# A change to a kernel

A Trainium2 kernel in Tile for eight cores. Each change is traced through the code before it is run; then its result is given, and at the end why.

## The inputs

From the reference program:

~~~python
kernel_name = 'mk_audio_tower_d1_tok_audfeat256_r4_fd2af5'
~~~

The reference program's inputs, by name, type and shape, before any split over the cores:

~~~text
x: bfloat16 [32, 750, 64]
L0_tok_w: bfloat16 [5, 1, 64]
L0_tok_b: bfloat16 [64]
L0_tok_gamma: bfloat16 [64]
L0_tok_beta: bfloat16 [64]
L0_tok_alpha: bfloat16 [64]
L0_attn_f_in_w: bfloat16 [256, 64]
L0_attn_f_conv_w: bfloat16 [128, 4]
L0_attn_f_conv_b: bfloat16 [128]
L0_attn_f_xproj_w: bfloat16 [48, 128]
L0_attn_f_dt_w: bfloat16 [128, 16]
L0_attn_f_dt_b: bfloat16 [128]
L0_attn_f_A_log: bfloat16 [128, 16]
L0_attn_f_D: bfloat16 [128]
L0_attn_f_out_w: bfloat16 [64, 128]
L0_attn_b_in_w: bfloat16 [256, 64]
L0_attn_b_conv_w: bfloat16 [128, 4]
L0_attn_b_conv_b: bfloat16 [128]
L0_attn_b_xproj_w: bfloat16 [48, 128]
L0_attn_b_dt_w: bfloat16 [128, 16]
L0_attn_b_dt_b: bfloat16 [128]
L0_attn_b_A_log: bfloat16 [128, 16]
L0_attn_b_D: bfloat16 [128]
L0_attn_b_out_w: bfloat16 [64, 128]
L0_ffn_gate_w: bfloat16 [64, 8]
L0_ffn_gate_b: bfloat16 [8]
L0_ffn_W1: bfloat16 [8, 64, 128]
L0_ffn_b1: bfloat16 [8, 128]
L0_ffn_W2: bfloat16 [8, 128, 64]
L0_ffn_b2: bfloat16 [8, 64]
~~~

## The kernel

This version passes the check below.

~~~python
import itertools
import concourse.bass as bass
import concourse.tile as tile
from concourse import mybir
from concourse.replica_groups import get_cc_xor_peer_info
BF = mybir.dt.bfloat16
F32 = mybir.dt.float32
ACT = mybir.ActivationFunctionType
ALU = mybir.AluOpType
PSUM = bass.MemoryType.PSUM
DRAM = bass.MemoryType.DRAM
T = 375
K = 188
TP = 2 * K
R = 192
NB = 4
NG = 4
NS = 16
E = 8
P4 = 94
def input_shard_spec():
    return {"x": (("core_a", "core_b", "hbm"), None, None)}
def kernel(tc, ins, outs):
    nc = tc.nc
    out = outs[0]
    with tc.tile_pool(name="cst", bufs=1) as cst, \
            tc.tile_pool(name="wk", bufs=2) as wk, \
            tc.tile_pool(name="it", bufs=2) as it, \
            tc.tile_pool(name="dr", bufs=1, space=DRAM) as dr, \
            tc.tile_pool(name="pg", bufs=3, space=PSUM) as pg, \
            tc.tile_pool(name="pb", bufs=3, space=PSUM) as pb, \
            tc.tile_pool(name="py", bufs=2, space=PSUM) as py:
        Kern(nc, tc, ins, out, cst, wk, it, dr, pg, pb, py).run()
def flat(ap):
    n = len(ap.shape)
    names = " ".join("abcdefg"[: n - 1])
    return ap.rearrange("p %s -> p (%s)" % (names, names)) if n > 2 else ap
class Kern:
    def __init__(self, nc, tc, ins, out, cst, wk, it, dr, pg, pb, py):
        self.__dict__.update(locals())
    def gps(self, shape, dt=F32):
        return self.pg.tile(shape, dt, name="g", tag="g")
    def exp_table(self):
        self.nc.scalar.preload_act_table_set("natural_log_exp_and_others")
    def setup(self):
        nc, cst, ins = self.nc, self.cst, self.ins
        V = nc.vector
        self.xr = [cst.tile([125, 2, 6 * 64], BF, name="xr%d" % i) for i in range(2)]
        def load_x(eng, i):
            eng.dma_start(self.xr[i][:],
                          ins["x"][2 * i:2 * i + 2, :, :].rearrange("b (p j) c -> p b (j c)", j=6))
        def row(ap):
            return ap.rearrange("(o c) -> o c", o=1)
        idf = cst.tile([128, 128], F32, name="idf")
        nc.gpsimd.memset(idf[:], 0.0)
        nc.gpsimd.affine_select(out=idf[:], in_=idf[:], compare_op=ALU.not_equal, fill=1.0, base=0,
                                pattern=[[-1, 128]], channel_multiplier=1)
        load_x(nc.sync, 0)
        self.prow = cst.tile([9, 64], BF, name="prow")
        nc.scalar.dma_start(self.prow[0:5, :], ins["L0_tok_w"][:, 0, :])
        for r, nm in enumerate(("b", "gamma", "beta", "alpha")):
            (nc.scalar if r % 2 else nc.sync).dma_start(self.prow[5 + r:6 + r, :], row(ins["L0_tok_" + nm][:]))
        self.inw, self.cw, self.al, self.xp, self.dtw, self.ow, self.vrow = {}, {}, {}, {}, {}, {}, {}
        for d in ("f", "b"):
            pre = "L0_attn_%s_" % d
            e1, e2 = (nc.sync, nc.gpsimd) if d == "f" else (nc.sync, nc.sync)
            self.inw[d] = cst.tile([128, 2, 64], BF, name="inw" + d)
            self.cw[d] = cst.tile([128, 4], BF, name="cw" + d)
            self.xp[d] = cst.tile([48, 128], BF, name="xp" + d)
            self.dtw[d] = cst.tile([128, 16], BF, name="dtw" + d)
            self.vrow[d] = cst.tile([3, 128], BF, name="vrow" + d)
            self.al[d] = cst.tile([128, 16], BF, name="al" + d)
            self.ow[d] = cst.tile([64, 128], BF, name="ow" + d)
            e1.dma_start(self.inw[d][:], ins[pre + "in_w"][:, :].rearrange("(s p) c -> p s c", p=128))
            e2.dma_start(self.cw[d][:], ins[pre + "conv_w"][:, :])
            for r, nm in enumerate(("conv_b", "dt_b", "D")):
                (e1 if r == 1 else e2).dma_start(self.vrow[d][r:r + 1, :], row(ins[pre + nm][:]))
            e1.dma_start(self.xp[d][:], ins[pre + "xproj_w"][:, :])
            e2.dma_start(self.dtw[d][:], ins[pre + "dt_w"][:, :])
            e2.dma_start(self.al[d][:], ins[pre + "A_log"][:, :])
            e1.dma_start(self.ow[d][:], ins[pre + "out_w"][:, :])
            if d == "f":
                load_x(nc.sync, 1)
        self.w1 = cst.tile([128, E, 128], BF, name="w1")
        self.gw = cst.tile([128, 2, E], BF, name="gw")
        V.memset(self.gw[:], 0.0)
        for s in range(2):
            nc.sync.dma_start(self.w1[64 * s:64 * s + 64, :, :], ins["L0_ffn_W1"][:, :, :].rearrange("e c h -> c e h"))
            nc.sync.dma_start(self.gw[64 * s:64 * s + 64, s, :], ins["L0_ffn_gate_w"][:, :])
        self.b1 = cst.tile([E, 128], BF, name="b1")
        nc.sync.dma_start(self.b1[:], ins["L0_ffn_b1"][:, :])
        self.w2 = cst.tile([128, E, 64], BF, name="w2")
        nc.sync.dma_start(self.w2[:], ins["L0_ffn_W2"][:, :, :].rearrange("e h c -> h e c"))
        self.b2 = cst.tile([64, 2, 256], BF, name="b2")
        nc.gpsimd.memset(self.b2[:], 0.0)
        for i in range(4):
            for b in range(2):
                r = (2 * i + b) * E
                nc.sync.dma_start(self.b2[r:r + E, b, 64 * i:64 * i + 64], ins["L0_ffn_b2"][:, :])
        self.gb = cst.tile([P4, E], BF, name="gb")
        nc.sync.dma_start(self.gb[:], ins["L0_ffn_gate_b"][:].partition_broadcast(P4))
        self.bof = cst.tile([128, 128], F32, name="bof")
        V.memset(self.bof[:], 0.0)
        V.memset(self.bof[0:64, 0:64], -1.0 / 64)
        V.memset(self.bof[64:128, 64:128], -1.0 / 64)
        self.ones = cst.tile([128, TP], BF, name="ones")
        V.memset(self.ones[:], 1.0)
        self.zero = cst.tile([128, 256], BF, name="zero")
        V.memset(self.zero[:], 0.0)
        self.eps3 = cst.tile([128, 1], F32, name="eps3")
        V.memset(self.eps3[:], 1e-3)
        self.eps5 = cst.tile([128, 1], F32, name="eps5")
        V.memset(self.eps5[:], 1e-5)
        self.exp_table()
        self.xT = [cst.tile([128, 756], BF, name="xT%d" % i) for i in range(2)]
        self.h = [cst.tile([128, TP], BF, name="h%d" % i) for i in range(2)]
        self.xn = [cst.tile([128, 384], BF, name="xn%d" % i) for i in range(2)]
        for i in range(2):
            V.memset(self.xT[i][:, 0:1], 0.0)
            V.memset(self.xT[i][:, 751:756], 0.0)
            V.memset(self.h[i][:, T:TP], 0.0)
            V.memset(self.xn[i][:, 0:3], 0.0)
            V.memset(self.xn[i][:, 3 + TP:], 0.0)
        self.idb = cst.tile([128, 128], BF, name="idb")
        V.tensor_copy(self.idb[:], idf[:])
        self.junk = self.pb.tile([128, TP], F32, name="junk", tag="pbt")
        self.warm(11)
        self.blk = {0: self.gather(0)}
        pp = self.gps([128, 16])
        prow2 = cst.tile([9, 2, 64], BF, name="prow2")
        V.tensor_copy(prow2[:], self.prow[:].rearrange("r (o c) -> r o c", o=1).broadcast_to([9, 2, 64]))
        nc.tensor.matmul(pp[:, 0:9], flat(prow2[:]), self.idb[0:9, 0:9], start=True, stop=True)
        self.pc = cst.tile([128, 9], F32, name="pc")
        V.tensor_copy(self.pc[:], pp[:, 0:9])
        self.dg = cst.tile([128, 6, 128], BF, name="dg")
        for k in range(6):
            V.tensor_scalar_mul(self.dg[:, k, :], self.idb[:], self.pc[:, k:k + 1])
        self.oma = cst.tile([128, 1], F32, name="oma")
        self.bob = cst.tile([128, 128], BF, name="bob")
        self.cen = cst.tile([128, 128], BF, name="cen")
        self.idf = idf
    def setup_g(self):
        V = self.nc.vector
        V.tensor_scalar(self.oma[:], self.pc[:, 8:9], -1.0, 1.0, ALU.mult, ALU.add)
        yield
        V.tensor_scalar_mul(self.bob[:], self.bof[:], -1.0)
        yield
        V.tensor_add(self.cen[:], self.idf[:], self.bof[:])
        yield
    def buffers(self):
        cst, G = self.cst, self.nc.gpsimd
        self.dtu = [cst.tile([128, 2, 2, R], BF, name="dtu%d" % i) for i in range(4)]
        self.stg = [cst.tile([16, 5 * 2 * R], BF, name="stg%d" % i) for i in range(2)]
        self.apair = [cst.tile([128, NG, 2, R], F32, name="apair%d" % i) for i in range(3)]
        self.afl = [cst.tile([128, NG, 2, 2, R], BF, name="afl%d" % i) for i in range(3)]
        self.hs = [cst.tile([128, NG * 2 * R + 4], BF, name="hs%d" % i) for i in range(2)]
        for t in self.stg:
            G.memset(t[:], 0.0)
        for t in self.dtu + self.apair + self.afl:
            G.memset(t[:][..., 0:2], 0.0)
            G.memset(t[:][..., 2 + K:], 0.0)
        for t in self.hs:
            G.memset(t[:, 0:4], 0.0)
            G.memset(t[:, NG * 2 * R:], 0.0)
    def warm(self, n):
        for _ in range(n):
            self.nc.tensor.matmul(self.junk[:], self.zero[:, 0:128], self.ones[:, 0:TP], start=True, stop=True)
    def wps(self, shape, dt=F32):
        return self.py.tile(shape, dt, name="wps", tag="y")
    def weights_g(self, d):
        nc, cst = self.nc, self.cst
        W = self.W[d] = {}
        cwf = cst.tile([128, 4], F32, name="cwf" + d)
        nc.vector.tensor_copy(cwf[:], self.cw[d][:])
        A = W["A"] = cst.tile([128, 16], F32, name="A" + d)
        nc.scalar.activation(A[:], self.al[d][:], ACT.Exp)
        wt = cst.tile([128, 5, 2, 64], BF, name="wt" + d)
        for j in range(4):
            nc.vector.tensor_scalar_mul(
                wt[:, j, :, :], self.inw[d][:, 0:1, :].broadcast_to([128, 2, 64]), cwf[:, j:j + 1])
            yield
        nc.vector.tensor_copy(wt[:, 4, :, :], self.inw[d][:, 1:2, :].broadcast_to([128, 2, 64]))
        ps = self.wps([128, 5, 128], BF)
        for j in range(5):
            nc.tensor.transpose(ps[:, j, :], flat(wt[:, j, :, :]), self.idb[:])
        ps2 = W["ps2"] = self.wps([128, 512], BF)
        nc.tensor.transpose(ps2[:, 0:48], self.xp[d][:], self.idb[0:48, 0:48])
        nc.tensor.transpose(ps2[0:16, 128:256], self.dtw[d][:], self.idb[:])
        nc.tensor.transpose(ps2[:, 384:387], self.vrow[d][:], self.idb[0:3, 0:3])
        yield
        nc.vector.tensor_scalar_mul(A[:], A[:], -1.0)
        yield
        dtT = cst.tile([16, 128], BF, name="dtT" + d)
        nc.vector.tensor_copy(dtT[:], ps2[0:16, 128:256])
        ps3 = self.wps([128, 128])
        nc.tensor.matmul(ps3[:], self.xp[d][0:16, :], dtT[:], start=True, stop=True)
        yield
        wT = W["wT"] = cst.tile([128, 5, 128], BF, name="wT" + d)
        nc.vector.tensor_copy(wT[:], ps[:])
        yield
        vc = W["vc"] = cst.tile([128, 3], F32, name="vc" + d)
        nc.vector.tensor_copy(vc[:], ps2[:, 384:387])
        W["cb"], W["db"] = vc[:, 0:1], vc[:, 1:2]
        xpT = W["xpT"] = cst.tile([128, 48], BF, name="xpT" + d)
        nc.vector.tensor_copy(xpT[:], ps2[:, 0:48])
        yield
        wd = W["wd"] = cst.tile([128, 128], BF, name="wd" + d)
        nc.vector.tensor_copy(wd[:], ps3[:])
        yield
    def late_weights_g(self):
        nc, cst = self.nc, self.cst
        for d in "fb":
            W = self.W[d]
            dd = W["dd"] = cst.tile([128, 128], BF, name="dd" + d)
            nc.vector.tensor_scalar_mul(dd[:], self.idb[:], W["vc"][:, 2:3])
            yield
        for d in "fb":
            W = self.W[d]
            ps = self.gps([128, 64], BF)
            nc.tensor.transpose(ps[:], self.ow[d][:], self.idb[0:64, 0:64])
            ps3 = self.gps([128, 64])
            nc.tensor.matmul(ps3[:], self.ow[d][:], self.cen[0:64, 0:64], start=True, stop=True)
            cow = cst.tile([128, 3, 64], BF, name="cow" + d)
            nc.gpsimd.memset(cow[:], 0.0)
            W["cow"] = flat(cow[:])
            yield 2
            owT = W["owT"] = cst.tile([128, 64], BF, name="owT" + d)
            nc.vector.tensor_scalar_mul(owT[:], ps[:], 0.5)
            nc.vector.tensor_scalar_mul(cow[:, 1, :], ps3[:], 0.5)
            yield
        pb1 = self.gps([128, E], BF)
        nc.tensor.transpose(pb1[:], self.b1[:], self.idb[0:E, 0:E])
        yield 2
        self.b1c = cst.tile([128, E], F32, name="b1c")
        nc.vector.tensor_copy(self.b1c[:], pb1[:])
    def gather(self, bp):
        blk = self.wk.tile([125, 6, 2, 64], BF, name="blk", bufs=1)
        self.nc.vector.tensor_copy(blk[:], self.xr[bp][:].rearrange("p b (j c) -> p j b c", j=6))
        return blk
    def front_g(self, bp):
        nc, wk = self.nc, self.wk
        xT, h, xn = self.xT[bp], self.h[bp], self.xn[bp]
        xTv = xT[:, 1:751].rearrange("c (p j) -> c j p", j=6)
        blk = self.blk.pop(bp, None)
        if blk is None:
            blk = self.gather(bp)
            yield
        pts = []
        for g in range(2):
            ps = self.gps([128, 3, 128])
            for j in range(3):
                nc.tensor.matmul(ps[:, j, 0:125], flat(blk[:, 3 * g + j, :, :]), self.idb[0:125, 0:125],
                                 start=True, stop=True)
            pts.append(ps)
        yield 2
        nc.scalar.activation(xTv[:, 3:6, :], pts[1][:, :, 0:125], ACT.Copy)
        nc.vector.tensor_copy(xTv[:, 0:3, :], pts[0][:, :, 0:125])
        yield 2
        pc = self.gps([128, TP])
        for k in range(5):
            rhs = xT[:, k:k + 752].rearrange("c (k q two) -> c q k two", q=2, two=2)[:, :, :, 0]
            nc.tensor.matmul(pc[:].rearrange("c (q k) -> c q k", q=2), self.dg[:, k, :], rhs,
                             start=(k == 0), stop=False)
        nc.tensor.matmul(pc[:], self.dg[:, 5, :], self.ones[:], start=False, stop=True)
        yield 3
        st = wk.tile([128, 6], F32, name="st")
        nc.vector.bn_stats(st[:], pc[:, 0:T])
        mv = wk.tile([128, 4], F32, name="mv")
        nc.vector.bn_aggr(mv[:, 0:2], st[:])
        yield
        nc.vector.scalar_tensor_tensor(mv[:, 1:2], mv[:, 0:1], mv[:, 0:1], mv[:, 1:2], ALU.mult, ALU.add)
        pm = self.gps([128, 4])
        nc.tensor.matmul(pm[:, 0:2], self.bof[:], mv[:, 0:2], start=True, stop=True)
        yield 2
        gm = wk.tile([128, 10], F32, name="gm")
        nc.vector.tensor_copy(gm[:, 0:2], pm[:, 0:2])
        nc.vector.scalar_tensor_tensor(gm[:, 3:4], gm[:, 0:1], gm[:, 0:1], gm[:, 1:2], ALU.mult, ALU.add)
        nc.scalar.activation(gm[:, 4:5], gm[:, 3:4], ACT.Ln, bias=self.eps3[:], scale=-1.0)
        nc.scalar.activation(gm[:, 5:6], gm[:, 4:5], ACT.Exp, scale=-0.5)
        yield 2
        nc.vector.tensor_mul(gm[:, 6:7], gm[:, 5:6], self.pc[:, 6:7])
        nc.vector.scalar_tensor_tensor(gm[:, 7:8], gm[:, 0:1], gm[:, 6:7], self.pc[:, 7:8], ALU.mult, ALU.add)
        rl = wk.tile([128, TP], F32, name="rl", tag="rl", bufs=1)
        nc.scalar.activation(rl[:, 0:T], pc[:, 0:T], ACT.Relu, bias=gm[:, 7:8], scale=gm[:, 6:7])
        nc.vector.tensor_scalar_mul(gm[:, 8:10], gm[:, 6:8], self.pc[:, 8:9])
        a1 = wk.tile([128, TP], F32, name="a1", tag="a1", bufs=1)
        nc.vector.tensor_scalar(a1[:, 0:T], pc[:, 0:T], gm[:, 8:9], gm[:, 9:10], ALU.mult, ALU.add)
        yield 2
        nc.vector.scalar_tensor_tensor(h[:, 0:T], rl[:, 0:T], self.oma[:], a1[:, 0:T], ALU.mult, ALU.add)
        ph = self.gps([128, TP])
        nc.tensor.matmul(ph[:], self.cen[:], h[:], start=True, stop=True)
        rs = self.rstd(ph)
        yield 4
        nc.vector.tensor_mul(xn[:, 3:3 + TP].rearrange("c (k q) -> c q k", q=2),
                             ph[:].rearrange("c (q k) -> c q k", q=2),
                             rs[:].rearrange("c (q k) -> c q k", q=2))
        yield
    def rstd(self, ph):
        nc, wk = self.nc, self.wk
        sq = wk.tile([128, TP], BF, name="sq", bufs=1)
        nc.scalar.activation(sq[:], ph[:], ACT.Square)
        pq = self.gps([128, TP])
        if self.k < 0:
            self.warm(1)
        nc.tensor.matmul(pq[:], self.bob[:], sq[:], start=True, stop=True)
        lv = wk.tile([128, TP], F32, name="lv", tag="rl", bufs=1)
        nc.scalar.activation(lv[:], pq[:], ACT.Ln, bias=self.eps5[:])
        rs = wk.tile([128, TP], F32, name="rs", tag="a1", bufs=1)
        nc.scalar.activation(rs[:], lv[:], ACT.Exp, scale=-0.5)
        return rs
    def mov(self, u, b, off):
        v = self.xn[u["bp"]][64 * b:64 * b + 64, off:off + TP]
        return v.rearrange("c (k q) -> c q k", q=2)
    def proj_u(self, u, b):
        nc, w = self.nc, u["w"]
        if b == 0:
            u["U"] = self.wk.tile([128, 2, TP], BF, name="U", bufs=3)
        hb = slice(64 * b, 64 * b + 64)
        pu = self.gps([128, 2, K])
        for j in range(4):
            off = j if u["fwd"] else 6 - j
            nc.tensor.matmul(pu[:], w["wT"][hb, j, :], self.mov(u, b, off), start=(j == 0), stop=(j == 3))
        nc.scalar.activation(u["U"][:, b, :], flat(pu[:]), ACT.Silu, bias=w["cb"])
    def proj_z(self, u, b):
        nc, w = self.nc, u["w"]
        if b == 0:
            u["Z"] = self.cst.tile([128, 2, TP], BF, name="Z%d" % u["u"])
        hb = slice(64 * b, 64 * b + 64)
        pz = self.gps([128, 2, K])
        nc.tensor.matmul(pz[:], w["wT"][hb, 4, :], self.mov(u, b, 3), start=True, stop=True)
        nc.scalar.activation(u["Z"][:, b, :], flat(pz[:]), ACT.Silu)
    def delta(self, u, b):
        nc, cst, w, U, fwd = self.nc, self.cst, u["w"], u["U"], u["fwd"]
        if b == 0:
            u["dl"] = self.wk.tile([128, 2, 2, K], F32, name="dl", bufs=3)
        pd = self.gps([128, TP])
        nc.tensor.matmul(pd[:], w["wd"][:], U[:, b, :], start=True, stop=True)
        src = pd[:].rearrange("c (q k) -> c q k", q=2)
        if not fwd:
            src = src[:, ::-1, :]
        nc.scalar.activation(u["dl"][:, :, b, :], src, ACT.Softplus, bias=w["db"])
    def bc_rows(self, u, x, b, alloc=None):
        nc, w, U, fwd = self.nc, u["w"], u["U"], u["fwd"]
        stg = self.stg[u["u"] % 2]
        p = (alloc or self.gps)([16, 2, K])
        nc.tensor.matmul(flat(p[:]), w["xpT"][:, 16 + 16 * x:32 + 16 * x], U[:, b, :], start=True, stop=True)
        o = x * 4 * R + b * R + 2
        pitch = 2 * R + (0 if x == 0 else (1 if fwd else -1))
        dst = stg[:, o:o + 2 * pitch].rearrange("n (s f) -> n s f", s=2)[:, :, 0:K]
        return lambda: nc.vector.tensor_copy(dst, p[:] if fwd else p[:, ::-1, :])
    def bc_store(self, u, x):
        if x == 0:
            u["sc"] = self.dr.tile([2, NS, 4 * R], BF, name="sc%d" % u["u"])
        self.nc.sync.dma_start(u["sc"][x], self.stg[u["u"] % 2][:, x * 4 * R:(x + 1) * 4 * R])
        u["stored", x] = True
        for k in u.get(("wanted", x), ()):
            self.load(k, x)
    def side_engine(self, u):
        return self.nc.gpsimd if u["u"] else self.nc.vector
    def gate_sum(self, u):
        dl = u["dl"]
        u["dp"] = self.wk.tile([128, 2, K], F32, name="dp", bufs=3)
        self.side_engine(u).tensor_add(u["dp"][:], dl[:, 0, :, :], dl[:, 1, :, :])
    def gate_mul(self, u, b):
        nc, dl, U, fwd = self.nc, u["dl"], u["U"], u["fwd"]
        dtu = u["dtu"] = self.dtu[u["u"]]
        uv = U[:, b, :].rearrange("c (q k) -> c q k", q=2)
        if not fwd:
            uv = uv[:, ::-1, :]
        eng = self.side_engine(u)
        eng.tensor_mul(dtu[:, :, b, 2:2 + K], dl[:, :, b, :], uv)
        if not fwd:
            eng.memset(dtu[:, 0, b, 2 + K - 1:2 + K], 0.0)
    def gate_cb(self, u):
        stg = self.stg[u["u"] % 2]
        v = stg[:, 0:8 * R].rearrange("n (x s b r) -> n x s b r", x=2, s=2, b=2)
        u["CB"] = self.wk.tile([16, 2, K], BF, name="CB", bufs=2)
        self.side_engine(u).tensor_mul(u["CB"][:], v[:, 0, 0, :, 2:2 + K], v[:, 1, 0, :, 2:2 + K])
    def prep_g(self, units, zs):
        while self.tick % 8 != 1:
            yield
        self.hold = True
        jobs = [(self.proj_u, u, b) for u in units for b in range(2)]
        jobs += [(self.proj_z, u, b) for u in zs for b in range(2)]
        yield from self.paced(jobs, 2)
        yield from self.paced([(self.delta, u, b) for u in units for b in range(2)], 1)
        self.exp_table()
        self.hold = False
        for u in units:
            yield from self.rows_g(u)
    def rows_g(self, u):
        for x in range(2):
            cps = [self.bc_rows(u, x, b) for b in range(2)]
            if x == 0:
                self.gate_sum(u)
                self.gate_mul(u, 0)
            else:
                self.gate_mul(u, 1)
            yield 3
            for c in cps:
                c()
                yield
            self.bc_store(u, x)
        self.gate_cb(u)
        yield
    @staticmethod
    def paced(jobs, lead):
        for i, (f, *a) in enumerate(jobs):
            f(*a)
            if i == 1:
                yield lead
            elif i % 2:
                yield
    def open_unit(self, u, b):
        nc, w, U = self.nc, u["w"], u["U"]
        pcb = self.gps([128, K])
        nc.tensor.matmul(pcb[:], self.ones[0:16, 0:128], u["CB"][:, b, :], start=True, stop=True)
        y = self.py.tile([128, 2, K], F32, name="y", tag="y")
        uv = U[:, b, :].rearrange("c (q k) -> c q k", q=2)
        if not u["fwd"]:
            uv = uv[:, ::-1, :]
        nc.tensor.matmul(y[:], w["dd"][:], uv, start=True, stop=False)
        u.setdefault("y", []).append(y)
        def own():
            cd = self.wk.tile([128, K], BF, name="cd")
            nc.vector.tensor_mul(cd[:], pcb[:], u["dtu"][:, 0, b, 2:2 + K])
            nc.tensor.matmul(y[:, 0, :], self.idb[:], cd[:], start=False, stop=False)
        return own
    def close_unit(self, u, b):
        yz = u["Z"][:, b, :].rearrange("c (q k) -> c q k", q=2)
        yv = u["y"][b][:] if u["fwd"] else u["y"][b][:, ::-1, :]
        self.nc.vector.tensor_mul(yz, yv, yz)
    def exp_chunk(self, k, n):
        nc = self.nc
        u, g = self.us[k // 4], k % 4
        ap, af, A = self.apair[k % 3], self.afl[k % 3], u["w"]["A"]
        s = A[:, NG * g + n:NG * g + n + 1]
        nc.scalar.activation(af[:, n, :, :, 2:2 + K], u["dl"][:], ACT.Exp, scale=s)
        nc.scalar.activation(ap[:, n, :, 2:2 + K], u["dp"][:], ACT.Exp, scale=s)
    def load(self, k, x, n0=0):
        if k >= 16:
            return
        u, g = self.us[k // 4], k % 4
        if ("stored", x) not in u:
            u.setdefault(("wanted", x), []).append(k)
            return
        t = self.it.tile([128, NG, 2, 2 * R], BF, name="BC"[x] + "t")
        self.BC[x][k] = t
        src = u["sc"][x, NG * g + n0:NG * g + NG].rearrange("n f -> (n f)")
        self.nc.sync.dma_start(t[:, n0:].rearrange("p n s f -> p (n s f)"), src.partition_broadcast(128))
    def inputs(self, k):
        if k >= 16:
            return
        u = self.us[k // 4]
        bt = self.bt[k] = self.it.tile([128, NG, 2, 2 * R], BF, name="bt")
        if k == 0:
            return
        dv = u["dtu"][:].rearrange("p s b (o r) -> p o (s b r)", o=1).broadcast_to([128, NG, 4 * R])
        self.nc.gpsimd.tensor_tensor(bt[:].rearrange("p n s f -> p n (s f)"), dv,
                                     self.BC[0][k][:].rearrange("p n s f -> p n (s f)"), ALU.mult)
    def spread(self, n):
        ps = []
        for s in range(2):
            p = self.pb.tile([128, 2 * R], F32, name="spread", tag="pbt")
            self.nc.tensor.matmul(p[:], self.idb[0:16, n:n + 1].broadcast_to([16, 128]),
                                  self.stg[0][:, s * 2 * R:(s + 1) * 2 * R], start=True, stop=True)
            ps.append(p)
        return ps
    def inputs_first(self, n, ps):
        nc, u, bt = self.nc, self.us[0], self.bt[0]
        for s in range(2):
            nc.vector.tensor_tensor(bt[:, n, s, :], u["dtu"][:, s].rearrange("p b r -> p (b r)"), ps[s][:], ALU.mult)
    def inputs_rest(self):
        u, h = self.us[0], slice(2, NG)
        dv = u["dtu"][:].rearrange("p s b (o r) -> p o (s b r)", o=1).broadcast_to([128, 2, 4 * R])
        self.nc.gpsimd.tensor_tensor(self.bt[0][:, h].rearrange("p n s f -> p n (s f)"), dv,
                                     self.BC[0][0][:, h].rearrange("p n s f -> p n (s f)"), ALU.mult)
    def first_step(self, k, ns=None):
        if ns is None:
            ns = slice(0, NG)
        if k not in self.t1:
            self.t1[k] = self.it.tile([128, NG, 2 * R], BF, name="t1")
        self.nc.vector.tensor_tensor(self.t1[k][:, ns, :], self.afl[k % 3][:, ns, 1].rearrange("p n b r -> p n (b r)"),
                                     self.bt[k][:, ns, 0, :], ALU.mult)
    def keep_clock(self, u, b):
        nc = self.nc
        nc.tensor.matmul(flat(u["y"][b][:]), self.zero[:, 0:128], self.ones[:], start=False, stop=False)
    def order(self, k):
        return list(range(NG)) if self.us[k // 4]["fwd"] else list(range(NG - 1, -1, -1))
    def add(self, k, n):
        nc = self.nc
        p = self.pbt[k, n] = self.pb.tile([128, 2 * R], F32, name="pbt", tag="pbt")
        nc.tensor.matmul(p[:], self.idb[:], self.bt[k][:, n, 1, :], start=True, stop=False)
        nc.tensor.matmul(p[:], self.idb[:], self.t1[k][:, n, :], start=False, stop=True)
    def scan(self, k, n):
        nc, p = self.nc, self.pbt[k, n]
        hs, apf = self.hs[k % 2], flat(self.apair[k % 3][:])
        o = 2 + n * 2 * R
        a = apf[:, n * 2 * R:(n + 1) * 2 * R]
        if self.us[k // 4]["fwd"]:
            nc.vector.tensor_tensor_scan(hs[:, o + 1:o + 1 + 2 * R], a, p[:], 0.0, ALU.mult, ALU.add)
        else:
            nc.vector.tensor_tensor_scan(hs[:, o - 1:o - 1 + 2 * R][:, ::-1], a[:, ::-1], p[:, ::-1],
                                         0.0, ALU.mult, ALU.add)
    def outputs(self, k, part):
        nc, it = self.nc, self.it
        u, g = self.us[k // 4], k % 4
        hv = self.hs[k % 2][:, 2:2 + NG * 2 * R].rearrange("p (n f) -> p n f", n=NG)
        Ct = self.BC[1][k]
        V = nc.vector
        if part == 0:
            self.q = it.tile([128, NG, 2 * R], BF, name="q", bufs=1)
            V.tensor_tensor(self.q[:], self.afl[k % 3][:, :, 0].rearrange("p n b r -> p n (b r)"), hv, ALU.mult)
            self.q_done = k
            return
        s = 2 - part
        if part == 1:
            self.pr = it.tile([128, 2, NG, 2, R], BF, name="pr")
        pr = self.pr
        V.tensor_tensor(pr[:, s].rearrange("p n b r -> p n (b r)"), hv if s else self.q[:], Ct[:, :, s, :], ALU.mult)
        o = 2 if s == 0 else (3 if u["fwd"] else 1)
        last = g == NS // NG - 1 and s == 0
        for b in range(2):
            self.keep_clock(u, b)
            for n in range(NG):
                nc.tensor.matmul(u["y"][b][:, s, :], self.idb[:], pr[:, s, n, b, o:o + K],
                                 start=False, stop=last and n == NG - 1)
    @staticmethod
    def tok(ap, i):
        o = (i % 2) * K + i // 2
        return ap[:, o:o + 2 * P4 - 1:2]
    def ffn_g(self, bp):
        nc, wk, tok = self.nc, self.wk, self.tok
        us, h, fin = self.us[2 * bp:2 * bp + 2], self.h[bp], self.fin
        tail = bp == 1
        yield 4
        ph = self.gps([128, TP])
        nc.tensor.matmul(ph[:], self.cen[:], h[:], start=True, stop=False)
        for b in range(2):
            for n, u in enumerate(us):
                cow = u["w"]["cow"]
                nc.tensor.matmul(ph[:], cow[:, 64:192] if b == 0 else cow[:, 0:128], u["Z"][:, b, :],
                                 start=False, stop=(n == 1 and b == 1))
        rs = self.rstd(ph)
        yield 5
        x2 = wk.tile([128, TP], BF, name="x2", bufs=1)
        nc.vector.tensor_mul(x2[:], ph[:], rs[:])
        G8 = [P4, 8, E]
        pl = self.gps(G8)
        for i in range(4):
            nc.tensor.matmul(pl[:, 2 * i:2 * i + 2, :], tok(x2, i), flat(self.gw[:]), start=True, stop=True)
        gs, po = [[], []], {}
        def expert(b, e):
            hb = slice(64 * b, 64 * b + 64)
            if tail:
                p1 = self.pb.tile([128, TP], F32, name="p1", tag="pbt")
            else:
                p1 = self.gps([128, TP])
            nc.tensor.matmul(p1[:], self.w1[hb, e, :], x2[hb, :], start=True, stop=True)
            ge = wk.tile([128, TP], BF, name="ge%d_%d" % (b, e), bufs=1)
            gs[b].append(ge)
            nc.scalar.activation(ge[:], p1[:], ACT.Gelu, bias=self.b1c[:, e:e + 1])
        def open_out(b):
            hb = slice(64 * b, 64 * b + 64)
            po[b] = self.gps([P4, 4, 64])
            nc.tensor.matmul(flat(po[b][:]), cwT[:], self.b2[:, b, :], start=True, stop=False)
            for i in range(4):
                nc.tensor.matmul(po[b][:, i, :], tok(h, i), self.idb[:, hb], start=False, stop=False)
                for u in us:
                    nc.tensor.matmul(po[b][:, i, :], tok(u["Z"][:, b, :], i), u["w"]["owT"][:], start=False, stop=False)
        def second(b, i):
            p2 = self.py.tile([P4, E, 64], F32, name="p2", tag="y") if tail else self.gps([P4, E, 64])
            for e in range(E):
                nc.tensor.matmul(p2[:, e, :], tok(gs[b][e], i), self.w2[:, e, :], start=(e == 0), stop=(e == E - 1))
            return p2
        def weigh(b, i, p2):
            wy = wk.tile([P4, E, 64], BF, name="wy")
            c = cw[:, 2 * i + b, :].rearrange("p (e o) -> p e o", o=1).broadcast_to([P4, E, 64])
            nc.vector.tensor_mul(wy[:], p2[:], c)
            return wy
        def total(b, i, wy):
            for e in range(E):
                nc.tensor.matmul(po[b][:, i, :], self.idb[0:P4, 0:P4], wy[:, e, :], start=False,
                                 stop=(i == 3 and e == E - 1))
        jobs = [(n // 8, n % 8) for n in range(16)]
        def more(n=2):
            for be in jobs[:n]:
                expert(*be)
            del jobs[:n]
        if tail:
            more(3)
        yield 2
        lg = wk.tile(G8, F32, name="lg", bufs=1)
        nc.vector.tensor_tensor(lg[:], pl[:], self.gb[:].rearrange("p (o e) -> p o e", o=1).broadcast_to(G8), ALU.add)
        m8 = wk.tile(G8, F32, name="m8", bufs=1)
        for i in range(8):
            nc.vector.max(m8[:, i, :], lg[:, i, :])
            if i % 4 == 3:
                yield
        lc = wk.tile(G8, F32, name="lc", bufs=1)
        nc.vector.tensor_sub(lc[:], lg[:], m8[:, :, 0:1].broadcast_to(G8))
        mk = wk.tile(G8, F32, name="mk", bufs=1)
        nc.vector.tensor_tensor(mk[:], lg[:], m8[:, :, 1:2].broadcast_to(G8), ALU.is_ge)
        while not tail and self.tick % 8 != 1:
            yield
        self.hold = True
        th = wk.tile(G8, F32, name="th", bufs=1)
        nc.scalar.activation(th[:], lc[:], ACT.Tanh, scale=0.5)
        more()
        yield 2
        more(1)
        den = wk.tile(G8, F32, name="den", bufs=1)
        nc.vector.tensor_scalar(den[:], th[:], -1.0, 1.0, ALU.mult, ALU.add)
        nc.vector.reciprocal(den[:], den[:])
        ex = wk.tile(G8, F32, name="ex", bufs=1)
        nc.vector.scalar_tensor_tensor(ex[:], th[:], 1.0, den[:], ALU.add, ALU.mult)
        yield
        more()
        sm = wk.tile([P4, 16], F32, name="sm", bufs=1)
        nc.vector.reduce_sum(sm[:, 0:8], ex[:], axis=mybir.AxisListType.X)
        nc.vector.tensor_mul(mk[:], mk[:], ex[:])
        nc.vector.reciprocal(sm[:, 8:16], sm[:, 0:8])
        cw = wk.tile(G8, F32, name="cwt", bufs=1)
        nc.vector.tensor_mul(cw[:], mk[:], sm[:, 8:16].rearrange("p (i o) -> p i o", o=1).broadcast_to(G8))
        cwb = wk.tile([P4, 64], BF, name="cwb", bufs=1)
        nc.vector.tensor_copy(cwb[:], flat(cw[:]))
        yield
        pcw = self.gps([64, P4])
        nc.tensor.matmul(pcw[:], cwb[:], self.idb[0:P4, 0:P4], start=True, stop=True)
        more()
        yield
        cwT = wk.tile([64, P4], BF, name="cwT", bufs=1)
        nc.vector.tensor_copy(cwT[:], pcw[:])
        if not tail:
            while jobs:
                more()
                yield
            self.exp_table()
            self.hold = False
            yield 5
        for b in range(2):
            open_out(b)
            p2 = second(b, 0)
            yield 2
            pend = None
            for i in range(4):
                more()
                nxt = second(b, i + 1) if i < 3 else None
                wy = weigh(b, i, p2)
                if pend:
                    total(*pend)
                pend = (b, i, wy)
                p2 = nxt
                yield 2
            total(*pend)
            yield 2
            nc.vector.tensor_copy(fin[:, 2 * bp + b, :], flat(po[b][:]))
            yield
    def send(self, cc, sem, lo, n, every):
        nc, tc = self.nc, self.tc
        mine = self.fin[:, lo:lo + n, :]
        out = self.out.rearrange("(r s) t c -> s r t c", s=4)
        def store(src, r0, cnt):
            for b in range(n):
                o = out[lo + b, r0:r0 + cnt]
                nc.sync.dma_start(o[:, 0:372, :].rearrange("r (p i) c -> p r (i c)", i=4), src[0:93, :, b, :])
                nc.sync.dma_start(o[:, 372:375, :].rearrange("r (p i) c -> p r (i c)", i=3), src[93:94, :, b, 0:192])
        for arm in tc.SwitchCoreId([mybir.EngineType.Pool, mybir.EngineType.SP]):
            rank, node = arm.logical % 8, arm.node_id_4
            if rank == 0:
                inc = 0
                for r in range(1, 8):
                    inc += bin(get_cc_xor_peer_info(arm.logical + r, r, node_id_4=node).peer_dma_mask).count("1")
                if lo == 0:
                    cc.wait_entry_barrier(synchronizes=[every[:]])
                store(mine.rearrange("p (r b) f -> p r b f", r=1), 0, 1)
                cc.wait_inc(sem, inc, acquire=[every[:]])
                store(every[:], 1, 7)
            else:
                peer = get_cc_xor_peer_info(arm.logical, rank, node_id_4=node)
                cc.remote_dma(every[:, rank - 1], mine, remote_sem=sem, pid=peer.peer_pid,
                              routing_id=peer.peer_routing_id, dma_engine_mask=peer.peer_dma_mask)
    def point(self):
        for s in self.sides:
            if s["wait"] > 0:
                s["wait"] -= 1
                continue
            while s["jobs"] and s["jobs"][0][0] <= self.k:
                try:
                    s["wait"] = (next(s["jobs"][0][1]) or 1) - 1
                    break
                except StopIteration:
                    s["jobs"].pop(0)
        self.tick += 1
        if not self.hold:
            self.chunk()
    def chunk(self):
        if self.exps and self.exps[0][0] <= self.q_done + 3 and "dp" in self.us[self.exps[0][0] // 4]:
            self.exp_chunk(*self.exps.pop(0))
    def run(self):
        nc, tc, cst = self.nc, self.tc, self.cst
        with tc.manual_schedule():
            self.setup()
            self.fin = cst.tile([P4, NB, 256], BF, name="fin")
            self.every = [cst.tile([P4, 7, n, 256], BF, name="every%d" % i) for i, n in enumerate((2, 1, 1))]
            self.W, self.BC, self.bt, self.t1, self.pbt = {}, ({}, {}), {}, {}, {}
            self.hold, self.q_done, self.k, self.tick = False, -1, -1, 0
            self.buffers()
            fill = itertools.chain(self.setup_g(), self.weights_g("f"), self.weights_g("b"))
            fills, warms = (3, 0, 6, 0, 1, 2, 0, 9, 0), (2, 0, 4, 0, 4, 0, 4, 4, 0)
            for n, _ in enumerate(self.front_g(0)):
                for _ in range(fills[n]):
                    next(fill, None)
                self.warm(warms[n])
            us = self.us = [dict(u=2 * bp + q, bp=bp, fwd=(q == 0), d="fb"[q]) for bp in range(2) for q in range(2)]
            W = self.W
            us[0]["w"] = us[2]["w"] = W["f"]
            u = us[0]
            for b in range(2):
                self.proj_u(u, b)
            for _ in fill:
                pass
            us[1]["w"] = us[3]["w"] = W["b"]
            for b in range(2):
                self.proj_u(us[1], b)
            cps = [self.bc_rows(u, 0, b, self.wps) for b in range(2)]
            for c in cps:
                c()
            self.bc_store(u, 0)
            for v in us[:2]:
                for b in range(2):
                    self.delta(v, b)
            self.exp_table()
            self.inputs(0)
            spread = self.spread(0)
            cps = [self.bc_rows(u, 1, b, self.wps) for b in range(2)]
            for c in cps:
                c()
            self.load(0, 0, 2)
            self.load(1, 0)
            self.bc_store(u, 1)
            self.load(0, 1)
            self.gate_sum(u)
            for b in range(2):
                self.gate_mul(u, b)
            self.exps = [(k, n) for k in range(16) for n in self.order(k)]
            for n in range(2 * NG):
                self.chunk()
            self.inputs_rest()
            for n in range(2):
                self.inputs_first(n, spread)
                if n == 0:
                    spread = self.spread(1)
                self.first_step(0, slice(n, n + 1))
                self.add(0, n)
            self.inputs(1)
            self.sides = [dict(wait=0, jobs=jobs) for jobs in (
                [(0, self.late_weights_g()), (0, self.rows_g(us[1])), (3, self.prep_g(us[2:4], us))],
                [(0, self.front_g(1)), (8, self.ffn_g(0))])]
            for k in range(16):
                self.k = k
                u = us[k // 4]
                self.load(k + 2, 0)
                self.load(k + 1, 1)
                if k:
                    self.inputs(k + 1)
                o = self.order(k)
                own = []
                for i, n in enumerate(o):
                    if k == 0 and i == 1:
                        self.gate_cb(u)
                    self.scan(k, n)
                    if k == 0 and i < 2:
                        self.first_step(0, slice(2 + i, 3 + i))
                        self.add(0, 2 + i)
                    if k and i == 0:
                        self.add(k, o[3])
                    if k % 4 == 0:
                        if k and i > 1:
                            self.close_unit(us[k // 4 - 1], i - 2)
                        if i == 3:
                            own.append(self.open_unit(u, 0))
                    self.point()
                if k + 1 < 16:
                    while self.exps and self.exps[0][0] <= k + 1:
                        self.exp_chunk(*self.exps.pop(0))
                    self.first_step(k + 1)
                    for n in self.order(k + 1)[:3]:
                        self.add(k + 1, n)
                    if k % 4 == 0:
                        own.append(self.open_unit(u, 1))
                    self.point()
                for part in range(3):
                    self.outputs(k, part)
                    if own:
                        own.pop(0)()
                    self.point()
            for s in self.sides:
                for _, g in s["jobs"]:
                    for _ in g:
                        pass
            self.junk = self.gps([128, TP])
            self.warm(4)
            for b in range(2):
                self.close_unit(us[3], b)
            self.k = -1
            for i, _ in enumerate(self.ffn_g(1)):
                if i < 3:
                    self.warm((0, 4, 1)[i])
        with tc.collective(replica_groups=[list(range(8))], shared_outs=[e[:] for e in self.every], sems=3) as cc:
            for i, (lo, n) in enumerate(((0, 2), (2, 1), (3, 1))):
                self.send(cc, cc.sems[i], lo, n, self.every[i])
~~~

## The check

Each version is built for the chip and then run in the instruction-level simulator with its race detector on. The run must end, and the outputs must be finite and agree with the reference within bounds. A version can fail by a data race, a semaphore race, a deadlock, NaN or inf, wrong values, a read of memory that it has not written, or a refusal by the build. The simulator fills memory that was never written with NaN and refuses most reads of bytes that still belong to an earlier tile. Tile gives a tile its slot at its first write; tiles of one tag take their slots in the order in which the code first writes them, while other ready work may be reordered; a deadlock over slots is found when the kernel is built. The race detector takes semaphore waits and drains, with what follows from them, as order. Queue order serves between TensorE's matmuls and transposes, except in the row-tile case below; on another engine it does not order a compute instruction's write after an earlier compute instruction's read, whatever the distance. It also counts as data races, when nothing orders them, two engines on one PSUM bank and 32-partition quadrant, reads included; two matmuls from different row tiles of one tiling mode into one bank and quadrant; and two Pool instructions in which different Q7 cores both read or both write the same 16 partitions, the cores being counted from each operand's start partition. A wait on an engine's compute instruction covers its earlier compute instructions. Most reads of SBUF or PSUM bytes last written under another tensor's name are refused, padding included.

## Change 1, to the kernel above

~~~diff
--- before.py
+++ after.py
@@ -212,7 +212,7 @@
         for d in "fb":
             W = self.W[d]
             dd = W["dd"] = cst.tile([128, 128], BF, name="dd" + d)
-            nc.vector.tensor_scalar_mul(dd[:], self.idb[:], W["vc"][:, 2:3])
+            nc.gpsimd.tensor_scalar_mul(dd[:], self.idb[:], W["vc"][:, 2:3])
             yield
         for d in "fb":
             W = self.W[d]
@@ -225,8 +225,8 @@
             W["cow"] = flat(cow[:])
             yield 2
             owT = W["owT"] = cst.tile([128, 64], BF, name="owT" + d)
-            nc.vector.tensor_scalar_mul(owT[:], ps[:], 0.5)
-            nc.vector.tensor_scalar_mul(cow[:, 1, :], ps3[:], 0.5)
+            nc.scalar.activation(owT[:], ps[:], ACT.Copy, scale=0.5)
+            nc.scalar.activation(cow[:, 1, :], ps3[:], ACT.Copy, scale=0.5)
             yield
         pb1 = self.gps([128, E], BF)
         nc.tensor.transpose(pb1[:], self.b1[:], self.idb[0:E, 0:E])
@@ -235,7 +235,7 @@
         nc.vector.tensor_copy(self.b1c[:], pb1[:])
     def gather(self, bp):
         blk = self.wk.tile([125, 6, 2, 64], BF, name="blk", bufs=1)
-        self.nc.vector.tensor_copy(blk[:], self.xr[bp][:].rearrange("p b (j c) -> p j b c", j=6))
+        (self.nc.gpsimd if bp else self.nc.vector).tensor_copy(blk[:], self.xr[bp][:].rearrange("p b (j c) -> p j b c", j=6))
         return blk
     def front_g(self, bp):
         nc, wk = self.nc, self.wk
@@ -254,7 +254,10 @@
             pts.append(ps)
         yield 2
         nc.scalar.activation(xTv[:, 3:6, :], pts[1][:, :, 0:125], ACT.Copy)
-        nc.vector.tensor_copy(xTv[:, 0:3, :], pts[0][:, :, 0:125])
+        if bp:
+            nc.scalar.activation(xTv[:, 0:3, :], pts[0][:, :, 0:125], ACT.Copy)
+        else:
+            nc.vector.tensor_copy(xTv[:, 0:3, :], pts[0][:, :, 0:125])
         yield 2
         pc = self.gps([128, TP])
         for k in range(5):
@@ -284,7 +287,10 @@
         nc.scalar.activation(rl[:, 0:T], pc[:, 0:T], ACT.Relu, bias=gm[:, 7:8], scale=gm[:, 6:7])
         nc.vector.tensor_scalar_mul(gm[:, 8:10], gm[:, 6:8], self.pc[:, 8:9])
         a1 = wk.tile([128, TP], F32, name="a1", tag="a1", bufs=1)
-        nc.vector.tensor_scalar(a1[:, 0:T], pc[:, 0:T], gm[:, 8:9], gm[:, 9:10], ALU.mult, ALU.add)
+        if bp:
+            nc.scalar.activation(a1[:, 0:T], pc[:, 0:T], ACT.Identity, bias=gm[:, 9:10], scale=gm[:, 8:9])
+        else:
+            nc.vector.tensor_scalar(a1[:, 0:T], pc[:, 0:T], gm[:, 8:9], gm[:, 9:10], ALU.mult, ALU.add)
         yield 2
         nc.vector.scalar_tensor_tensor(h[:, 0:T], rl[:, 0:T], self.oma[:], a1[:, 0:T], ALU.mult, ALU.add)
         ph = self.gps([128, TP])
@@ -301,7 +307,7 @@
         nc.scalar.activation(sq[:], ph[:], ACT.Square)
         pq = self.gps([128, TP])
         if self.k < 0:
-            self.warm(1)
+            self.warm(2)
         nc.tensor.matmul(pq[:], self.bob[:], sq[:], start=True, stop=True)
         lv = wk.tile([128, TP], F32, name="lv", tag="rl", bufs=1)
         nc.scalar.activation(lv[:], pq[:], ACT.Ln, bias=self.eps5[:])
@@ -347,7 +353,10 @@
         o = x * 4 * R + b * R + 2
         pitch = 2 * R + (0 if x == 0 else (1 if fwd else -1))
         dst = stg[:, o:o + 2 * pitch].rearrange("n (s f) -> n s f", s=2)[:, :, 0:K]
-        return lambda: nc.vector.tensor_copy(dst, p[:] if fwd else p[:, ::-1, :])
+        src = p[:] if fwd else p[:, ::-1, :]
+        if u["u"]:
+            return lambda: nc.scalar.activation(dst, src, ACT.Copy)
+        return lambda: nc.vector.tensor_copy(dst, src)
     def bc_store(self, u, x):
         if x == 0:
             u["sc"] = self.dr.tile([2, NS, 4 * R], BF, name="sc%d" % u["u"])
@@ -800,13 +809,13 @@
                     for _ in g:
                         pass
             self.junk = self.gps([128, TP])
-            self.warm(4)
+            self.warm(6)
             for b in range(2):
                 self.close_unit(us[3], b)
             self.k = -1
             for i, _ in enumerate(self.ffn_g(1)):
                 if i < 3:
-                    self.warm((0, 4, 1)[i])
+                    self.warm((0, 9, 5)[i])
         with tc.collective(replica_groups=[list(range(8))], shared_outs=[e[:] for e in self.every], sems=3) as cc:
             for i, (lo, n) in enumerate(((0, 2), (2, 1), (3, 1))):
                 self.send(cc, cc.sems[i], lo, n, self.every[i])
~~~

### Trace

1. The diff, hunk by hunk.
 - `dd`: `nc.vector.tensor_scalar_mul` becomes Pool; reads `idb` and `vc[:, 2:3]`, writes `dd`, all SBUF.
 - `owT` and `cow[:, 1, :]`: two DVE multiplies by 0.5 out of PSUM (`ps` bf16, `ps3` fp32) become ScalarE `Copy` with `scale=0.5`.
 - `gather(1)`: the copy `xr[1]` to `blk` moves to Pool; `gather(0)` stays on DVE.
 - `front_g(1)`: the `xTv[:, 0:3, :]` copy from `pts[0]` moves to ScalarE.
 - `front_g(1)`: `a1` becomes ScalarE `Identity` with bias `gm[:, 9:10]` and scale `gm[:, 8:9]`.
 - `rstd`: `warm(1)` becomes `warm(2)` while `self.k < 0`.
 - `bc_rows`: for units 1, 2 and 3 the copy PSUM `p` to `stg` moves to ScalarE.
 - Tail: `warm(4)` becomes 6, and `(0, 4, 1)` becomes `(0, 9, 5)`, all into `junk`.

2. Do the two Pool operations touch PSUM? The Trainium skill's PSUM page says GpSimd cannot reach PSUM. `vc` is `cst.tile([128, 3], F32, ...)`, the SBUF copy of `ps2[:, 384:387]`; `idb`, `dd`, `xr` and `blk` come from `cst` and `wk`. None is PSUM. `dd` is a [128,128] bf16 product by a [128,1] fp32 per-partition scalar. `blk` is [125,6,2,64], one partition dim and three free dims, with its partitions in dim 0.

3. Could Pool instructions on different Q7 cores meet on 16 partitions? `dd`, `idb`, `vc`, `xr[1]` and `blk` all start at partition 0. Pool neighbours are `inputs`, `gate_*` of units 1 to 3, the `cow` memset and the pad memsets, which also start at partition 0. Core k therefore always serves partitions 16k to 16k+15, and the core rule has nothing to catch.

4. Is `dd` written before its reader? At k=0 the `point()` after i=0 takes the first job of side 0, writing `dd` of f. The `point()` after i=1 writes `dd` of b. `open_unit(us[0], 0)` is issued at i=3 and reads f's; `open_unit(us[1], 0)` comes at k=4. The write precedes both in code, so Tile records a Pool-to-PE dependency on a named tile, where before it was DVE to PE.

5. `blk` has `bufs=1`: can Pool overwrite block 0 early, or wait for ever? `blk` 0 is read by the six matmuls of `front_g(0)`, all issued before the k loop. `front_g(1)` starts in the first `point()` at k=0, pops nothing and calls `gather(1)`. The new tile waits for a release that rests on those matmuls, and for the `xr[1]` load on the sync queue. Neither depends on a later Pool instruction. Both blocks write all 125 x 768 elements that the matmuls read.

6. `owT` and `cow`: is ScalarE legal here? The PSUM page gives ScalarE reads of any dtype at element alignment, so bf16 `ps` is allowed; outputs are bf16 in SBUF. `out = func(scale * in + bias)` with `Copy` and an immediate scale of 0.5 gives the old product. `ps` and `ps3` are separate PSUM tiles, hence separate banks. The Pool memset of `cow` precedes the ScalarE write of its middle third, a write-after-write across engines on one tile that Tile tracks. `ffn_g(0)` uses them from k=8.

7. `front_g(1)` transposes: both `xTv` halves are now read by ScalarE from `pts[1]` and `pts[0]`, [128,3,128] fp32 = 1536 bytes, one bank each. Columns written remain `j` 0 to 2 and 3 to 5 of 1:751, with borders 0 and 751:756 set in `setup`. The five shifted reads find the same bytes written.

8. `a1`: does ScalarE wait on something behind it? Order is `gm[:, 6:7]`, `gm[:, 7:8]` on DVE, `rl` on ScalarE, `gm[:, 8:10]` on DVE, then `a1` on ScalarE. The `gm[:, 8:10]` product needs only `gm[:, 6:8]` and `pc[:, 8:9]`, so DVE does not wait on ScalarE there. Scale is column 8 and bias column 9, matching the old multiply then add. Both readers of the PSUM `pc` are now on one engine, with one fewer cross-engine bank pairing. Tag `a1` has one slot: `a1` is read by the `h` instruction, then `rs` is written; that sequence keeps its order.

9. Tables: does `Identity` or `Copy` fall outside the active set? The Trainium skill's ScalarE page says copy and identity are fillers in every set and that a load is placed before an activation that needs one. During `hold` with Silu or Softplus the same applies.

10. `bc_rows`, unit 1: `p` is [16,2,188] fp32, 1504 bytes. For x=0, b=1: o = 192+2 = 194, pitch 384, end 194+768 = 962, within 1920. For x=1, b=1, backward: o = 768+192+2 = 962, pitch 383, end 1728. The destination is unchanged. The reversed read `p[:, ::-1, :]` is a middle-dim step of minus 188; `delta` already gives ScalarE such an operand, and an AP step is signed there. Does `src` bind late across the two lambdas? Each call of `bc_rows` has its own `dst` and `src`, so no.

11. `stg` ordering: `stg[0]` is written by Pool memset, DVE (unit 0), then ScalarE (unit 2). Its readers are the `spread` matmuls, DMA stores and `gate_cb`, all on named tile `stg0` and earlier in code. ScalarE's writes for unit 2 wait for them through Tile. `gate_cb` of units 1 to 3 is on Pool and reads after the copies. The two `p` tiles occupy `g` slots until the copies, at the same code points as before, so slot demand is unaltered.

12. Added warms: is the `junk` lifetime longer, so that a `g` slot cycle forms? In the tail `junk`, `ph` and `pq` hold three `g` slots. Yields: the first gives `warm(0)`, the second `warm(9)`. Then `x2` consumes `ph`, and `pl` is the fourth tile, while `warm(5)` after the third yield still writes `junk`. `pl` can take the slot of `pq` or `ph`, both last read before it. The old tuple had 1 at that same point, so the last-access position is the same. In `front_g(0)`, `junk` is the `pbt` tile and all warms finish before `spread`. Each warm is one start/stop matmul of zeros over all of `junk`, from one row tile, and nothing reads it.

13. Weighing: nothing fails in the traced places. The riskiest new accesses are the ScalarE writes to `stg`, closed by Tile's tracking of the same tile and by the unchanged `dst` slices. Residual doubt rests with builder acceptance of Pool `tensor_scalar_mul` with a pointer scalar and of `Copy` with a scale. The forecast is a pass.

Verdict before the run: it passes the check (chance of passing: 88 in 100).

### Result

The version deadlocked.

~~~text
concourse.bass_interp.DeadlockException: Deadlock detected!
Tile g_759 (needed by I-760, InstMatmult from kernel.py::311) is waiting for a slot of tag 'g' (without tag= or offset=, a tile's tag is its name) of pool 'pg' (bufs=3); all of that tag's slots are held by g_748, g_750, g_755.
If the tiles on a line above must be live at the same time, raise bufs= for their tag or give some of them another tag.
Core 0, ins I-762, InstActivation from kernel.py::313 deadlocked waiting for instruction I-760, InstMatmult from kernel.py::311 to complete in instruction I-762
Core 0, ins I-764, InstActivation from kernel.py::315 deadlocked waiting for instruction I-762, InstActivation from kernel.py::313 to complete in instruction I-764
Core 0, ins I-765, InstActivation from kernel.py::447 deadlocked waiting for instruction I-764, InstActivation from kernel.py::315 to start in instruction I-765
Core 0, ins I-766, InstActivation from kernel.py::448 deadlocked waiting for instruction I-765, InstActivation from kernel.py::447 to start in instruction I-766
Core 0, ins I-775, InstMatmult from kernel.py::502 deadlocked waiting for instruction I-760, InstMatmult from kernel.py::311 to start in instruction I-775
Core 0, ins I-776, InstMatmult from kernel.py::503 deadlocked waiting for instruction I-775, InstMatmult from kernel.py::502 to start in instruction I-776
Core 0, ins I-777, InstActivation from kernel.py::447 deadlocked waiting for instruction I-766, InstActivation from kernel.py::448 to start in instruction I-777
Core 0, ins I-778, InstActivation from kernel.py::448 deadlocked waiting for instruction I-777, InstActivation from kernel.py::447 to start in instruction I-778
Core 0, ins I-781, InstActivation from kernel.py::358 deadlocked waiting for instruction I-778, InstActivation from kernel.py::448 to start in instruction I-781
Core 0, ins I-782, InstTensorScalarPtr from kernel.py::510 deadlocked waiting for instruction I-776, InstMatmu
~~~

## Trying a fix

I-760 is the pq matmul in rstd of front_g(1). At the last point of k=1, rows_g(us[1]) takes two g slots for its x=1 products, then ph takes the third; these are likely g_748, g_750 and g_755. pq is the fourth tile, g_759. The first product is freed by its copy three points later, before scan(2, 3). The change put that copy, I-781, on ScalarE, behind I-762 (lv), I-764 (rs) and the exps I-765 to I-778; lv waits for pq, which closes the ring. On DVE only three scans stand before it, with their adds already issued before pq. A repair can free that slot without passing ScalarE. The x=0 copies precede rstd, and units 2 and 3 meet no rstd, so they may stay. The last line is cut.

~~~diff
--- before.py
+++ after.py
@@ -355,5 +355,5 @@
         dst = stg[:, o:o + 2 * pitch].rearrange("n (s f) -> n s f", s=2)[:, :, 0:K]
         src = p[:] if fwd else p[:, ::-1, :]
-        if u["u"]:
+        if u["u"] > 1 or (u["u"] == 1 and x == 0):
             return lambda: nc.scalar.activation(dst, src, ACT.Copy)
         return lambda: nc.vector.tensor_copy(dst, src)
~~~

Unit 1's x=1 copies return to DVE, where scan(2, 0) to scan(2, 2) can finish without pq, so the first copy frees its slot. Recounting the other places with four g tiles finds releases that wait for nothing behind the request: the pts and owT copies, pm, and the pcb reads at k=4 and k=8. Unit 1's staging now has two writing engines on disjoint columns, which Tile tracks. A hidden race or a numerical fault elsewhere in the change remains the smaller risk. Chance of passing: 90 in 100.

The patched version passed the check.

The run confirms that the ring is gone for the check; the patched version was not run on a chip. The patch cures the fault and gives up only unit 1's two x=1 copies on ScalarE; the x=0 copies and units 2 and 3 keep it. Whether the second x=1 copy could stay there too was not tested. In the cause, "the exps I-765 to I-778" is too wide: I-775 and I-776 are matmuls. The recount also left out pcb reads that free a slot elsewhere: at k=0, for instance, `pc` of `front_g(1)` is the fourth tile beside both of the b direction's weight tiles and the second `pcb`, whose read waits for nothing behind that request.

## Why change 1 failed

Three `g` slots serve both side generators. A fourth tile is safe only if some held tile's release does not depend on it. Inside `tc.manual_schedule()` ScalarE takes its instructions in the order in which the code writes them, so a release placed behind `lv` does. `ph` cannot help either, since its last reader, the `xn` multiply, needs `rs`. Before the change the release sat on DVE, ahead of anything that needed `pq`.

On a chip. The build stops while the instructions are being ordered, so no program exists and nothing reaches a chip.

The trace in hindsight. Step 11 went wrong: "The two `p` tiles occupy `g` slots until the copies, at the same code points as before, so slot demand is unaltered." Demand was indeed unaltered, but the engine that frees the slots was not, and the step assumed that this does not matter.

Stepping the two `sides` lists point by point would have shown it: `rows_g` reaches its x=1 `yield 3` in the same point in which `front_g(1)` makes `ph` and `pq`, with `bufs=3`. The patched version keeps those code points and the same demand, and changes only the releasing engine.

Step 12 looked for a `g` slot cycle only around `junk`. Step 8 asked whether ScalarE waits on something behind it, but only for `a1`; it also miscounted the readers of the PSUM `pc`, since `bn_stats` on DVE still reads it. Step 13 named the ScalarE writes to `stg` as riskiest and weighed their bytes and tracking, not their place in the queue.

To carry over. When the last read of a pool tile moves to another engine, list the tiles of that tag live at each point and check that no instruction ahead of the read on its new queue depends on a tile that can get its slot only through that read.
